# Software-pipeline placement of the deep-row stage (score, exponent, add, store) across the Vector, Scalar and GpSimd streams of a sparse graph-attention kernel

A Trainium2 kernel in raw Bass, reviewed for correctness before it was run.

## The reference

~~~python
import numpy as np
import jax
import jax.numpy as jnp
def _softmax(x, axis=-1):
    return jax.nn.softmax(x, axis=axis)
def _gelu(x):
    return jax.nn.gelu(x, approximate=True)
def _silu(x):
    return jax.nn.silu(x)
def _sigmoid(x):
    return jax.nn.sigmoid(x)
def _layernorm(x, axis=-1, eps=1e-5):
    m = jnp.mean(x, axis=axis, keepdims=True)
    v = jnp.var(x, axis=axis, keepdims=True)
    return (x - m) / jnp.sqrt(v + eps)
def _scatter_add(tgt, idx, src, axis=0):
    return tgt.at[idx].add(src)
def _segment_sum(src, seg, n):
    return jax.ops.segment_sum(src, seg, n)
kernel_name = 'mk_adj_preln_d1_adj_128_438da9'
def setup_inputs(seed: int = 0):
    np.random.seed(seed)
    _w = jnp.asarray
    def _rec_inputs():
        import jax
        import jax.numpy as jnp
        _gk = jax.random.key(seed)
        x = 0.0002279 + 0.9999 * jax.random.normal(jax.random.fold_in(_gk, 1), (8192, 128), jnp.float32)
        _a = jax.random.bernoulli(jax.random.fold_in(_gk, 2), 0.000488281, (8192, 8192))
        adj = _a.astype(jnp.int32)
        return x, adj
    x, adj = _rec_inputs()
    def _L0_gnn_setup():
        import jax, jax.numpy as jnp
        import numpy as np
        N, D = (8192, 128)
        key = jax.random.key(seed)
        k1, k2, k3 = jax.random.split(key, 3)
        adj = jax.random.randint(k1, (N, N), 0, 2, dtype=jnp.int32)
        emb = jax.random.normal(k2, (N, D), dtype=jnp.float32)
        attn = jax.random.normal(k3, (2 * D, 1), dtype=jnp.float32)
        return {'adj': adj, 'emb': emb, 'attn': attn}
    _L0_gnn_all = _L0_gnn_setup()
    _L0_gnn_in = {k: v for k, v in _L0_gnn_all.items() if k in ('attn', )}
    del _L0_gnn_all
    return {
        "x": x,
        "adj": adj,
        "L0_gnn_attn": _L0_gnn_in["attn"],
    }
def reference(x, adj, L0_gnn_attn):
    import jax
    import jax.numpy as jnp
    def _L0_gnn_ref(adj, emb, attn):
        import jax, jax.numpy as jnp
        import numpy as np
        N, D = (8192, 128)
        d = emb.shape[1]
        s_i = emb @ attn[:d]
        s_j = emb @ attn[d:]
        e = jax.nn.leaky_relu(s_i + s_j.T, negative_slope=0.2)
        neg_inf = jnp.float32(-1000000000.0)
        e = e + jnp.where(adj > 0, jnp.float32(0.0), neg_inf)
        alpha = jax.nn.softmax(e, axis=1)
        return alpha @ emb
    h = jnp.maximum(_layernorm(x, axis=-1), 0.0)
    x = x + _L0_gnn_ref(adj, h, L0_gnn_attn)
    return x
_drawn_inputs = setup_inputs
def setup_inputs(seed=0):
    import zlib
    import numpy as np
    out = dict(_drawn_inputs(seed))
    spreads = {}
    factors = {}
    for name, (base, spread) in spreads.items():
        noise = np.random.default_rng([zlib.crc32(name.encode()), seed]).standard_normal(out[name].shape)
        drawn = base * np.exp(spread * noise) if base else spread * noise
        out[name] = jnp.asarray(drawn.astype(out[name].dtype))
    for name, factor in factors.items():
        out[name] = (out[name] * factor).astype(out[name].dtype)
    return out
~~~

## The kernel before

This version passed the check below.

Parts that the change does not touch are left out, as marked.

~~~python
import concourse.bass as bass
from concourse import mybir
from contextlib import ExitStack
def graph_attention_kernel(nc: bass.Bass, x: bass.AP, adj: bass.AP, attn: bass.AP, out: bass.AP):
    fp32, bf16, i32 = mybir.dt.float32, mybir.dt.bfloat16, mybir.dt.int32
    ALU = mybir.AluOpType
    ACT = mybir.ActivationFunctionType
    AX = mybir.AxisListType
    ds = bass.ds
    P = 128
    N, D = x.shape
    TILES = N // P
    PAIRS = TILES // 2
    HALF = N // 2
    CHUNKS = 8
    WORDS = N // CHUNKS
    BANK = 512
    BANKS = WORDS // BANK
    QUARTERS = 4
    PART = WORDS // QUARTERS
    CAND = 8 * QUARTERS
    CODES = CAND * CHUNKS
    BIAS = (2 ** CHUNKS - 1) * WORDS // 2
    MANTISSA = 23
    INDEX = 10
    EXPONENT = 255 << MANTISSA
    FIRST = (127 + INDEX) * WORDS - 1
    EMPTY = WORDS - 0.5
    SKIP = float(2 ** 20)
    COLS = D + 4
    ONE, SJ, SI, ROW = D, D + 1, D + 2, D + 3
    REC = CAND + 2
    SLOTS = 12
    OWN = 4
    SEG = 8
    SEGS = PAIRS // SEG
    DEEP = 16
    CLOSING = 3
    BODY = PAIRS - CLOSING
    DEEP_PARTS = (3, 3, 3, 3, 4)
    DEEP_MIX = 6
    FAR = float(2 * N)
    MASKED = -1.0e9
    NOTHING = -1.0e30
    EPS = 1e-5
    CALM = 31.99
    XC = 4
    XT = TILES // XC
    RING = 3
    IDS = 4
    DC = 32
    DW = N // DC
    DB = DW // P
    LONE = 4
    EARLY = 23
    FIRST_STEP = EARLY + 1
    LAST = 1
    LONE_CAP = (64, 32)
    LONE_PARTS = (4, 2)
    LONE_TILES = (slice(0, 2 * EARLY), slice(2 * EARLY, TILES))
    LONE_BUFS = 3
    DEAD = 40
    table = nc.dram_tensor("h_table", [N + 1, COLS], fp32).ap()
# ... lines 64 to 68 left out
    with ctx:
        def sb(name, shape, dt):
            return ctx.enter_context(nc.sbuf_tensor(name, shape, dt))
        def pb(name, shape, dt):
            return ctx.enter_context(nc.psum_tensor(name, shape, dt))
        def sem(name):
            return ctx.enter_context(nc.semaphore(name))
# ... lines 76 to 325 left out
        FIND = 14
        FLAG = 6
        SCORE = 6
        MIX = 18
        FIND_M = 13
        SCORE_M = 4
        MIX_M = 18
        SIZING = 11
        LONE_MARK = 6
        LONE_HOT = 8
        LONE_IDS = 6
        FAR_STEPS = 11
        MIXES = {p: [p - 2] for p in range(2, PAIRS)}
# ... lines 339 to 378 left out
        def _(pool):
# ... lines 380 to 401 left out
            for c in range(CHUNKS):
                nc.gpsimd.memset(code_mask[:, c:c + 1], 2 ** c * WORDS + WORDS - 1)
            nc.gpsimd.memset(fill[:, :], SKIP)
            nc.gpsimd.memset(floor[:, :, :], EMPTY)
            nc.gpsimd.memset(fresh[:, :], 0.0)
            nc.gpsimd.iota(entry[:, :], pattern=[[1, P]], base=-int(FAR), channel_multiplier=0,
                           allow_small_or_imprecise_dtypes=True)
            nc.gpsimd.iota(tile_no[:, :], pattern=[[1, TILES]], base=1, channel_multiplier=0,
                           allow_small_or_imprecise_dtypes=True)
            nc.gpsimd.iota(row_far[:, :], pattern=[[1, TILES]], base=int(FAR), channel_multiplier=TILES,
                           allow_small_or_imprecise_dtypes=True)
            nc.gpsimd.iota(h_all[:, :, ROW], pattern=[[1, TILES]], base=1, channel_multiplier=TILES,
                           allow_small_or_imprecise_dtypes=True)
            nc.gpsimd.memset(near_m[:, :, :], 0.0)
            nc.gpsimd.memset(x_m[:, :], 0.0).then_inc(near_zeroed, 1)
            pool.wait_ge(near_zeroed, 2)
            nc.gpsimd.memset(fill[:, 0:1], float(WORDS // 2))
            nc.gpsimd.memset(fill[:, 2 * OWN:2 * OWN + 1], float(WORDS // 2))
            nc.gpsimd.memset(floor[:, 0, 0:1], -1.0)
            nc.gpsimd.memset(floor[:, 2, 0:1], -1.0)
            nc.gpsimd.memset(fresh[:, 0:1], NOTHING).then_inc(consts, 1)
            last = slice((XC - 1) * XT, TILES)
            pool.wait_ge(scaled, 2 * XC)
            for t in range((XC - 1) * XT, TILES):
                nc.gpsimd.tensor_scalar(h_all[:, t, 0:D], x_all[:, t, :], rstd[:, t:t + 1], shift[:, t:t + 1],
                                        ALU.mult, ALU.add).then_inc(pool_scaled, 1)
            pool.wait_ge(pool_scaled, XT)
            nc.gpsimd.tensor_scalar(h_all[:, last, 0:D], h_all[:, last, 0:D], 0.0, None, ALU.max).then_inc(h_last, 1)
            for c in range(XC):
                pool.wait_ge(scores_ready, 2 * c + 2)
                pool.dma_start(table_t[:, c * XT:(c + 1) * XT, :], h_all[:, c * XT:(c + 1) * XT, :]) \
                    .then_inc(table_out, 16)
            pool.wait_ge(h_mean_ready, 2)
            pool.dma_start(table[0:1, :], mean_row).then_inc(table_out, 16)
            pool.wait_ge(table_out, 16 * (XC + 1))
            last_code = pool.to_reg(N)
            last_row = pool.to_reg(N - 1)
            pool.sem_inc(far_free, 1)
            def gather_pair(p):
                pool.wait_ge(near_id_ready, p + 1)
                if p >= RING:
                    pool.wait_ge(pair_mixed, p - RING + 1)
                for k in range(SLOTS):
                    pool.indirect_dma_start(
                        out=near[:, p % RING, k, :], out_offset=None, in_=table,
                        in_offset=bass.IndirectOffsetOnAxis(ap=near_id[:, p % IDS, k:k + 1], axis=0),
                        bounds_check=last_code, oob_is_err=False).then_inc(near_in[p % RING], 16)
            def gather_m(m, slots):
                if slots[0] == 0:
                    pool.wait_ge(id_m_ready, m + 1)
                    if m > 0:
                        pool.wait_ge(mixed_m_ready, m)
                    pool.indirect_dma_start(
                        out=x_m[:, :], out_offset=None, in_=x,
                        in_offset=bass.IndirectOffsetOnAxis(ap=row_m[:, m % 2:m % 2 + 1], axis=0),
                        bounds_check=last_row, oob_is_err=False).then_inc(x_m_in, 16)
                for k in slots:
                    pool.indirect_dma_start(
                        out=near_m[:, k, :], out_offset=None, in_=table,
                        in_offset=bass.IndirectOffsetOnAxis(ap=id_m[:, k:k + 1], axis=0),
                        bounds_check=last_code, oob_is_err=False).then_inc(near_m_in, 16)
            def store_m(m):
                pool.wait_ge(mixed_m_ready, m + 1)
                for e in range(2):
                    pool.wait_ge(stored[e], 16 * (m + 1) * SEG // 2)
                pool.indirect_dma_start(
                    out=out, out_offset=bass.IndirectOffsetOnAxis(ap=row_m[:, m % 2:m % 2 + 1], axis=0),
                    in_=mixed_m[:, 0, :], in_offset=None,
                    bounds_check=last_row, oob_is_err=False).then_inc(stored_m, 16)
            def load_lone(b):
                pool.wait_ge(lone_id_ready[b], 1)
                pool.indirect_dma_start(
                    out=lone_x[b], out_offset=None, in_=x,
                    in_offset=bass.IndirectOffsetOnAxis(ap=lone_id[b][:, 0:1], axis=0),
                    bounds_check=last_row, oob_is_err=False).then_inc(lone_x_in[b], 16)
            def store_lone(b):
                pool.wait_ge(lone_out_ready[b], 1)
                for e in range(2):
                    pool.wait_ge(stored[e], 16 * (((EARLY, PAIRS)[b] + 1 - e) // 2))
                pool.indirect_dma_start(
                    out=out, out_offset=bass.IndirectOffsetOnAxis(ap=lone_id[b][:, 0:1], axis=0),
                    in_=lone_out[b], in_offset=None,
                    bounds_check=last_row, oob_is_err=False).then_inc(lone_stored[b], 16)
            for p in range(PAIRS):
                gather_pair(p)
                if p == FIRST_STEP + 2:
                    load_lone(0)
                m = p // SEG - 1
                if m >= 0 and p % SEG < len(DEEP_PARTS):
                    at = sum(DEEP_PARTS[:p % SEG])
                    gather_m(m, range(at, at + DEEP_PARTS[p % SEG]))
                if m >= 0 and p % SEG == DEEP_MIX:
                    store_m(m)
                if p == FIRST_STEP + 3 + LONE_PARTS[0] - 1:
                    store_lone(0)
            load_lone(LAST)
            gather_m(SEGS - 1, range(0, DEEP))
            pool.wait_ge(sizes_ready, 2)
            tiles = pool.value_load(far_tiles[0:1, 0:1], min_val=1, max_val=TILES)
            parts = pool.value_load(far_parts[0:1, 0:1], min_val=1, max_val=DC)
            for e in range(2):
                pool.wait_ge(stored[e], 16 * PAIRS // 2)
            with pool.Fori(0, tiles) as t:
                with pool.Fori(0, parts) as c:
                    pool.wait_ge(far_out_ready, DC * t + c + 1)
                    pool.sem_inc(pool_passed, 1)
                    pool.indirect_dma_start(
                        out=out, out_offset=bass.IndirectOffsetOnAxis(ap=far_id[:, 0:1], axis=0),
                        in_=far_out, in_offset=None,
                        bounds_check=last_row, oob_is_err=False).then_inc(far_stored, 16)
                    pool.wait_ge(far_stored, 16 * DC * t + 16 * c + 16)
                    pool.sem_inc(far_free, 1)
            store_m(SEGS - 1)
            store_lone(LAST)
            pool.wait_ge(stored_m, 16 * SEGS)
            pool.wait_ge(lone_stored[0], 16)
            pool.wait_ge(lone_stored[LAST], 16)
        @block.scalar
        def _(act):
            act.wait_ge(consts, 1)
            def sign_tile(t, halves=(0, 1)):
                for h in halves:
                    n = 2 * t + h
                    act.wait_ge(adj_in[n % 4], 16 * (n // 4) + 16)
                    if n >= 4:
                        act.wait_ge(packed, n - 3)
                    nc.scalar.activation(sign_ring[:, n % 4, :], adj_ring[:, n % 4, :], ACT.Sign, bias=half_neg[:, :],
                                         accum_out=degree[:, t, h:h + 1]).then_inc(signed, 1)
            def root_quarter(c):
                cs = slice(c * XT, (c + 1) * XT)
                act.wait_ge(setup, 8 * c + 8)
                nc.scalar.activation(rstd[:, cs], var[:, cs], ACT.Sqrt).then_inc(std_ready, 1)
            def relu_quarter(c):
                act.wait_ge(scaled, 2 * c + 2)
                for t in range(c * XT, (c + 1) * XT):
                    nc.scalar.activation(h_all[:, t, 0:D], x_all[:, t, :], ACT.Relu,
                                         bias=shift[:, t:t + 1], scale=rstd[:, t:t + 1]).then_inc(h_ready, 1)
            def exp_pair(g):
                act.wait_ge(below_ready, g + 1)
                nc.scalar.activation(weight[:, g % 2, :], below[:, g % 2, :], ACT.Exp).then_inc(weight_ready, 1)
            def exp_m(m):
                act.wait_ge(below_m_ready, m + 1)
                nc.scalar.activation(weight_m[:, :], below_m[:, :], ACT.Exp, accum_out=total_m[:, :]) \
                    .then_inc(weight_m_ready, 1)
            def write_diagonals(g):
                i = g - BODY
                act.wait_ge(weight_d_ready, i + 1)
                if i >= 2:
                    act.wait_ge(closing_ready, i - 1)
                for k in range(4 * OWN):
                    nc.scalar.activation(diagonal[:, i % 2, k, :], ident[:, :], ACT.Copy,
                                         scale=weight_d[:, i, k:k + 1]).then_inc(diagonal_ready, 1)
            def close_pair(g):
                act.wait_ge(closing_ready, g - BODY + 1)
                act.wait_ge(stored[g % 2], 16 * (g // 2))
                nc.scalar.activation(mixed[:, g % 2, :, :].rearrange("p a d -> p (a d)"), closing[g - BODY], ACT.Copy) \
                    .then_inc(pair_mixed, 1)
            def store_pair(g):
                act.wait_ge(pair_mixed, g + 1)
                act.dma_start(out_t[:, 2 * g:2 * g + 2, :], mixed[:, g % 2, :, :]).then_inc(stored[g % 2], 16)
            root_quarter(0)
            root_quarter(1)
            relu_quarter(0)
            root_quarter(2)
            root_quarter(3)
            relu_quarter(1)
            sign_tile(0)
            relu_quarter(2)
            sign_tile(1)
            def exp_lone(b, c):
                part = lone_p[b][c % len(lone_p[b])]
                act.wait_ge(lone_masked[b], c + 1)
                nc.scalar.activation(part, part, ACT.Exp).then_inc(lone_exp[b], 1)
            def exp_step(p):
                for g in MIXES.get(p, []):
                    exp_pair(g)
                m = p // SEG - 1
                if m >= 0 and p % SEG == DEEP_MIX - 1:
                    exp_m(m)
                if FIRST_STEP <= p - 1 < FIRST_STEP + LONE_PARTS[0]:
                    exp_lone(0, p - 1 - FIRST_STEP)
            for p in range(1, PAIRS):
                sign_tile(2 * p, (0,))
                exp_step(p - 1)
                sign_tile(2 * p, (1,))
                sign_tile(2 * p + 1)
            exp_step(PAIRS - 1)
            act.wait_ge(signed, 4 * PAIRS)
            write_diagonals(BODY)
            exp_pair(BODY + 1)
            close_pair(BODY)
            write_diagonals(BODY + 1)
            close_pair(BODY + 1)
            store_pair(BODY + 1)
            for c in range(LONE_PARTS[LAST]):
                exp_lone(LAST, c)
            exp_pair(BODY + 2)
            write_diagonals(BODY + 2)
            close_pair(BODY + 2)
            store_pair(BODY + 2)
            act.wait_ge(sizes_ready, 2)
            tiles = act.value_load(far_tiles[0:1, 0:1], min_val=1, max_val=TILES)
            parts = act.value_load(far_parts[0:1, 0:1], min_val=1, max_val=DC)
            with act.Fori(0, tiles) as t:
                with act.Fori(0, parts) as c:
                    act.wait_ge(far_neg_ready, DC * t + c + 1)
                    act.sem_inc(act_passed, 1)
                    nc.scalar.activation(far_p, far_masked, ACT.Exp, bias=far_neg[:, :]).then_inc(far_exp, 1)
                    nc.scalar.activation(far_scale[:, :], far_old[:, :], ACT.Exp, bias=far_neg[:, :]) \
                        .then_inc(far_exp, 1)
                    act.wait_ge(far_turned, DC * t + c + 1)
                    act.sem_inc(act_passed, 1)
                    nc.scalar.activation(far_pt, far_u, ACT.Copy).then_inc(far_pt_ready, 1)
            exp_m(SEGS - 1)
        @block.vector
        def _(dve):
            nc.vector.memset(h_all[:, :, ONE:ONE + 1], 1.0).then_inc(ones_ready, 1)
            def stats_quarter(c):
                cs = slice(c * XT, (c + 1) * XT)
                m = 8 * c
                dve.wait_ge(x_in[c], 16)
                for t in range(c * XT, (c + 1) * XT):
                    nc.vector.bn_stats(out=stats[:, t, :], in_=x_all[:, t, :]).then_inc(stat_done, 1)
                dve.wait_ge(stat_done, (c + 1) * XT)
                nc.vector.tensor_tensor(mean[:, cs], stats[:, cs, 1], stats[:, cs, 4], ALU.add).then_inc(setup, 1)
                nc.vector.tensor_tensor(gap[:, cs], stats[:, cs, 1], stats[:, cs, 4], ALU.subtract).then_inc(setup, 1)
                nc.vector.tensor_tensor(var[:, cs], stats[:, cs, 2], stats[:, cs, 5], ALU.add).then_inc(setup, 1)
                dve.wait_ge(setup, m + 3)
                nc.vector.tensor_tensor(gap[:, cs], gap[:, cs], gap[:, cs], ALU.mult).then_inc(setup, 1)
                nc.vector.tensor_scalar(mean[:, cs], mean[:, cs], 0.5, None, ALU.mult).then_inc(setup, 1)
                nc.vector.tensor_scalar(var[:, cs], var[:, cs], 1.0 / D, EPS, ALU.mult, ALU.add).then_inc(setup, 1)
                dve.wait_ge(setup, m + 6)
                nc.vector.tensor_scalar(gap[:, cs], gap[:, cs], 0.25, None, ALU.mult).then_inc(setup, 1)
                dve.wait_ge(setup, m + 7)
                nc.vector.tensor_tensor(var[:, cs], var[:, cs], gap[:, cs], ALU.add).then_inc(setup, 1)
            def scale_quarter(c):
                cs = slice(c * XT, (c + 1) * XT)
                dve.wait_ge(std_ready, c + 1)
                nc.vector.reciprocal(rstd[:, cs], rstd[:, cs]).then_inc(scaled, 1)
                dve.wait_ge(scaled, 2 * c + 1)
                nc.vector.scalar_tensor_tensor(shift[:, cs], mean[:, cs], -1.0, rstd[:, cs], ALU.mult, ALU.mult) \
                    .then_inc(scaled, 1)
            def score_quarter(c, a):
                if c == 0 and a == 0:
                    dve.wait_ge(attn_in, 16)
                    dve.wait_ge(near_zeroed, 1)
                if c < XC - 1:
                    dve.wait_ge(h_ready, (c + 1) * XT)
                else:
                    dve.wait_ge(h_last, 1)
                if c > 0:
                    dve.wait_ge(scores_ready, 2 * c + a - 1)
                prods = products[:, a * XT * D:(a + 1) * XT * D].rearrange("p (t d) -> p t d", d=D)
                nc.vector.tensor_tensor(
                    prods, h_all[:, c * XT:(c + 1) * XT, 0:D],
                    attn_b[:, a * D:(a + 1) * D].unsqueeze(1).broadcast_to([P, XT, D]), ALU.mult) \
                    .then_inc(products_ready, 1)
                dve.wait_ge(products_ready, 2 * c + a + 1)
                nc.vector.tensor_reduce(h_all[:, c * XT:(c + 1) * XT, (SI, SJ)[a]], prods, AX.X, ALU.add) \
                    .then_inc(scores_ready, 1)
            def max_tile(t):
                p = t // 2
                dve.wait_ge(packed, 2 * t + 2)
                if t % 2 == 0 and p >= 2:
                    dve.wait_ge(listed, p - 1)
                for q in range(QUARTERS):
# ... lines 668 to 714 left out
            def flag_pair(p):
# ... lines 716 to 735 left out
                nc.vector.tensor_scalar(flag[:, p % 2, :], listable[:, ts], 0.0, None, ALU.is_lt) \
                    .then_inc(flagging, 1)
                if p % SEG == 0:
                    nc.vector.memset(prior[:, p % 2, 0:1], 0.0).then_inc(flagging, 1)
                else:
# ... lines 741 to 809 left out
            def add_pair(g):
# ... lines 811 to 826 left out
                for k in range(own):
                    for a in range(2):
# ... lines 829 to 833 left out
                        ins = nc.vector.scalar_tensor_tensor(
                            acc, near[:, e, slot, 0:D], weight_n[:, a * own + k:a * own + k + 1], base,
                            ALU.mult, ALU.add)
                        final = k == own - 1 and a == 1
                        ins.then_inc(pair_mixed if final else mixing, 1)
                        done += 1
# ... lines 840 to 851 left out
            def find_deep(m):
                f = FIND_M * m
                dve.wait_ge(listed, SEG * m + SEG)
                if m > 1:
                    dve.wait_ge(stored_m, 16 * (m - 1))
# ... lines 857 to 888 left out
                nc.vector.tensor_tensor(id_m[:, :], offset_m[:, :], absent_m[:, :], ALU.add).then_inc(id_m_ready, 1)
            def score_deep(m):
                s = SCORE_M * m
                dve.wait_ge(near_m_in, 16 * DEEP * (m + 1))
# ... lines 893 to 1013 left out
                if c == 0:
                    dve.wait_ge(lone[b], LONE_MARK + LONE_HOT + LONE_IDS)
                dve.wait_ge(lone_masking[b], 2 * c + 2)
                nc.vector.scalar_tensor_tensor(tiled, tiled, MASKED, lone_max[b].unsqueeze(1).broadcast_to(form),
                                               ALU.add, ALU.subtract).then_inc(lone_masked[b], 1)
            def lone_add(c):
                n = LONE_MARK + LONE_HOT + LONE_IDS
                acc = lone_acc[0:LONE_CAP[0], :]
                dve.wait_ge(lone_summed[0], c + 1)
                if c == 0:
                    nc.vector.tensor_copy(acc, lone_sum[0]).then_inc(lone[0], 1)
                else:
                    dve.wait_ge(lone[0], n + c)
                    nc.vector.tensor_tensor(acc, acc, lone_sum[0], ALU.add).then_inc(lone[0], 1)
            def lone_end(b):
                n = LONE_MARK + LONE_HOT + LONE_IDS + (LONE_PARTS[0], 0)[b]
                e = LONE_CAP[b]
                total = (lone_acc[0:e, :], lone_sum[b])[b]
                if b == 0:
                    dve.wait_ge(lone[0], n)
                else:
                    dve.wait_ge(lone_summed[b], LONE_PARTS[b])
                nc.vector.reciprocal(lone_inv[b][0:e, :], total[:, ONE:ONE + 1]).then_inc(lone[b], 1)
                dve.wait_ge(lone_x_in[b], 16)
                dve.wait_ge(lone[b], n + 1)
                nc.vector.scalar_tensor_tensor(lone_out[b][0:e, :], total[:, 0:D], lone_inv[b][0:e, 0:1],
                                               lone_x[b][0:e, :], ALU.mult, ALU.add).then_inc(lone_out_ready[b], 1)
            def lone_begin(p):
                if 0 <= p - FIRST_STEP - 3 < LONE_PARTS[0]:
                    lone_add(p - FIRST_STEP - 3)
                if p == FIRST_STEP + 3 + LONE_PARTS[0] - 1:
                    lone_end(0)
            def lone_step(p):
                if p == FIRST_STEP - 2:
                    lone_mark(0)
                if p == FIRST_STEP - 1:
                    lone_compact(0)
                if p == FIRST_STEP:
                    lone_bounds(0)
            def lone_close(p):
                if 0 <= p - FIRST_STEP < LONE_PARTS[0]:
                    lone_part(0, p - FIRST_STEP)
            stats_quarter(0)
            stats_quarter(1)
            scale_quarter(0)
            scale_quarter(1)
            stats_quarter(2)
            stats_quarter(3)
            scale_quarter(2)
            scale_quarter(3)
            for c in range(XC):
                for a in range(2):
                    score_quarter(c, a)
            dve.wait_ge(scores_ready, 2 * XC)
            nc.vector.tensor_reduce(extreme[:, 0:1], h_all[:, :, SJ], AX.X, ALU.max).then_inc(extreme_ready, 1)
            nc.vector.tensor_reduce(extreme[:, 1:2], h_all[:, :, SJ], AX.X, ALU.min, negate=True) \
                .then_inc(extreme_ready, 1)
            dve.wait_ge(h_summed, 1)
            nc.vector.memset(mean_row[:, D:COLS], 0.0).then_inc(h_mean_ready, 1)
            nc.vector.tensor_scalar(mean_row[:, 0:D], listing[0:1, 0:D], 1.0 / N, None, ALU.mult) \
                .then_inc(h_mean_ready, 1)
            dve.wait_ge(consts, 4)
            max_tile(0)
            dve.wait_ge(extreme_turned, 1)
            nc.vector.tensor_reduce(extreme_t[:, :], rank[0:2, 0:P], AX.X, ALU.max).then_inc(extreme_t_ready, 1)
            max_tile(1)
            find_pair(0)
            dve.wait_ge(extreme_spread, 1)
            nc.vector.tensor_scalar(most[:, :], rank[:, 128:129], -1.0, CALM, ALU.mult, ALU.add) \
                .then_inc(bounds_ready, 1)
            nc.vector.tensor_scalar(least_si[:, :], rank[:, 129:130], 1.0, -5.0 * CALM, ALU.mult, ALU.add) \
                .then_inc(bounds_ready, 1)
            nc.vector.tensor_copy(top_sj[:, :], rank[:, 128:129]).then_inc(bounds_ready, 1)
            dve.wait_ge(bounds_ready, 3)
            nc.vector.tensor_scalar(above[:, :], h_all[:, :, SI], most[:, 0:1], None, ALU.is_gt) \
                .then_inc(bounds_ready, 1)
            dve.wait_ge(bounds_ready, 4)
            nc.vector.scalar_tensor_tensor(wild[:, :], h_all[:, :, SI], least_si[:, 0:1], above[:, :],
                                           ALU.is_lt, ALU.max).then_inc(bounds_ready, 1)
            flag_pair(0)
            for p in range(1, PAIRS):
                mixes = MIXES.get(p, [])
                m = p // SEG - 1
                lone_begin(p)
                if m >= 0 and p % SEG == DEEP_MIX:
                    add_deep(m)
                max_tile(2 * p)
                for g in mixes:
                    score_pair(g)
                key_pair(p - 1)
                max_tile(2 * p + 1)
                find_pair(p)
                flag_pair(p)
                if m >= 0 and p % SEG == 0:
                    find_deep(m)
                if p == PAIRS - 1:
                    lone_mark(LAST)
                    key_pair(p)
                    weigh_pair(BODY)
                    lone_compact(LAST)
                    score_pair(BODY + 1)
                    find_deep(SEGS - 1)
                    weigh_pair(BODY + 1)
                    mark_severe()
                    lone_bounds(LAST)
                    for c in range(LONE_PARTS[LAST]):
                        lone_part(LAST, c)
                    size_loop()
                    dve.sem_inc(far_used, 1)
                    break
                lone_step(p)
                for g in mixes:
                    add_pair(g)
                if m >= 0 and p % SEG == DEEP_MIX - 1:
                    score_deep(m)
                lone_close(p)
            score_pair(BODY + 2)
            weigh_pair(BODY + 2)
            dve.wait_ge(sizes_ready, 2)
            tiles = dve.value_load(far_tiles[0:1, 0:1], min_val=1, max_val=TILES)
            parts = dve.value_load(far_parts[0:1, 0:1], min_val=1, max_val=DC)
            dve.wait_ge(sizing, SIZING)
            with dve.Fori(0, tiles) as t:
                with dve.Fori(0, parts) as c:
                    def step(k):
                        dve.wait_ge(far_step, FAR_STEPS * DC * t + FAR_STEPS * c + k)
                        dve.sem_inc(dve_passed, 1)
                    dve.wait_ge(far_free, DC * t + c + 1)
                    dve.sem_inc(dve_passed, 1)
                    dve.wait_ge(far_h_in, 16 * DC * t + 16 * c + 16)
                    dve.sem_inc(dve_passed, 1)
                    nc.vector.tensor_scalar(far_sj[:, :], far_h[:, :, SJ], 0.0, None, ALU.add) \
                        .then_inc(far_own_ready, 1)
                    nc.vector.tensor_scalar(far_si[:, :], h_all[:, ds(t, 1), SI], 0.0, None, ALU.add) \
                        .then_inc(far_step, 1)
                    nc.vector.tensor_scalar(far_id[:, :], far_rows[:, ds(t, 1)], 0.0, None, ALU.add) \
                        .then_inc(far_step, 1)
                    nc.vector.tensor_scalar(far_old[:, :], far_run[:, :], fresh[:, ds(c, 1)], None, ALU.add) \
                        .then_inc(far_step, 1)
                    dve.wait_ge(far_adj_in, 16 * DC * t + 16 * c + 16)
                    dve.sem_inc(dve_passed, 1)
                    nc.vector.tensor_scalar(far_pen, far_adj, 0.0, MASKED, ALU.is_le, ALU.mult).then_inc(far_masked_out, 1)
                    step(3)
                    dve.wait_ge(far_spread, DC * t + c + 1)
                    dve.sem_inc(dve_passed, 1)
                    nc.vector.tensor_scalar(far_raw, far_t, far_si[:, 0:1], None, ALU.add).then_inc(far_step, 1)
                    step(4)
                    nc.vector.scalar_tensor_tensor(far_leaky, far_raw, 0.2, far_raw, ALU.mult, ALU.max) \
                        .then_inc(far_step, 1)
                    step(5)
                    dve.wait_ge(far_masked_out, DC * t + c + 1)
                    dve.sem_inc(dve_passed, 1)
                    nc.vector.tensor_tensor(far_masked, far_leaky, far_pen, ALU.add).then_inc(far_step, 1)
                    step(6)
                    nc.vector.tensor_reduce(far_part[:, :], far_masked, AX.X, ALU.max).then_inc(far_step, 1)
                    step(7)
                    nc.vector.tensor_tensor(far_new[:, :], far_part[:, :], far_old[:, :], ALU.max).then_inc(far_step, 1)
                    step(8)
                    nc.vector.tensor_scalar(far_neg[:, :], far_new[:, :], -1.0, None, ALU.mult) \
                        .then_inc(far_neg_ready, 1)
                    nc.vector.tensor_scalar(far_run[:, :], far_new[:, :], 0.0, None, ALU.add).then_inc(far_step, 1)
                    dve.wait_ge(far_summed, DC * t + c + 1)
                    dve.sem_inc(far_used, 1)
                    nc.vector.scalar_tensor_tensor(far_acc, far_acc, far_scale[:, 0:1], far_sum,
                                                   ALU.mult, ALU.add).then_inc(far_step, 1)
                    step(10)
                    nc.vector.reciprocal(far_inv[:, :], far_acc[:, ONE:ONE + 1]).then_inc(far_step, 1)
                    step(11)
                    dve.wait_ge(far_x_in, 16 * DC * t + 16 * c + 16)
                    dve.sem_inc(dve_passed, 1)
                    nc.vector.scalar_tensor_tensor(far_out, far_acc[:, 0:D], far_inv[:, 0:1], far_x,
                                                   ALU.mult, ALU.add).then_inc(far_out_ready, 1)
            score_deep(SEGS - 1)
            add_deep(SEGS - 1)
            lone_end(LAST)
        @block.tensor
        def _(pe):
            pe.wait_ge(consts, 3)
            def sum_quarter(c):
                if c < XC - 1:
                    pe.wait_ge(h_ready, (c + 1) * XT)
                else:
                    pe.wait_ge(h_last, 1)
                for t in range(c * XT, (c + 1) * XT):
                    last = nc.tensor.matmul(listing[0:1, 0:D], h_all[:, t, ONE:ONE + 1], h_all[:, t, 0:D],
                                            start=(t == 0), stop=(t == TILES - 1))
                if c == XC - 1:
                    last.then_inc(h_summed, 1)
            def pack_tile(t):
                at = words[t % 3]
                if t >= 3:
                    pe.wait_ge(maxed, t - 2)
                for k in range(BANKS):
                    nc.tensor.matmul(at[:, k * BANK:(k + 1) * BANK], place_w[:, :],
                                     place[:, k * BANK:(k + 1) * BANK], start=True, stop=False)
                for c in range(CHUNKS):
                    h, o = c // (CHUNKS // 2), (c % (CHUNKS // 2)) * WORDS
                    n = 2 * t + h
                    if c % (CHUNKS // 2) == 0:
# ... lines 1213 to 1233 left out
            def list_pair(p):
                pe.wait_ge(hot_ready, 2 * p + 2)
                if p % SEG == 0 and p > 0:
                    pe.wait_ge(find_m, FIND_M * (p // SEG))
                for a in range(2):
                    last = nc.tensor.matmul(listing[:, 0:REC], one_hot[:, p % 2, a, :], cand[:, p % 2, a, :],
                                            start=(p % SEG == 0 and a == 0), stop=(p % SEG == SEG - 1 and a == 1))
                last.then_inc(listed, 1)
            def mix_pair(g):
# ... lines 1243 to 1272 left out
            def lone_matmuls(b, c):
# ... lines 1274 to 1276 left out
                pe.wait_ge(lone_exp[b], c + 1)
                if b == 0 and c > 0:
                    pe.wait_ge(lone[b], LONE_MARK + LONE_HOT + LONE_IDS + c)
                first, final = b == 0 or c == 0, b == 0 or c == LONE_PARTS[b] - 1
                for k in range(lt):
                    last = nc.tensor.matmul(lone_sum[b], part[:, k * e:(k + 1) * e], h_all[:, c * lt + k, 0:ONE + 1],
                                            start=(first and k == 0), stop=(final and k == lt - 1))
                last.then_inc(lone_summed[b], 1)
            pe.wait_ge(ones_ready, 1)
# ... lines 1286 to 1355 left out
_INS = ['x', 'adj', 'L0_gnn_attn']
_OUTS = [((8192, 128), 'float32')]
def kernel(**inputs):
# ... lines 1359 to 1364 left out
    for name in _INS:
        a = _np.ascontiguousarray(inputs[name])
        arrays[f"in_{name}_dram"] = a
        args.append(nc.dram_tensor(f"in_{name}_dram", a.shape, _mybir.dt.from_np(a.dtype), kind="ExternalInput").ap())
    for i, (shape, dtype) in enumerate(_OUTS):
        dt = _mybir.dt.from_np(_np.dtype(dtype))
        args.append(nc.dram_tensor(f"out_{i}_dram", shape, dt, kind="ExternalOutput").ap())
# ... lines 1372 to 1375 left out
~~~

## The change

Rows with too many neighbours for the per-pair slots are handled once per segment of eight pairs by the stages `score_deep`, `exp_m`, `add_deep` and `store_m`. The change runs these stages later: scoring moves into pair 6 of the following segment, right behind `score_pair`. The exponent follows in the Scalar step for pair 6, the weighted add opens pair 7, and the scatter goes out just before pair 7's gathers. The sixteen gathers thus get longer to land before the Vector engine needs them, and the arithmetic and all semaphore counts stay the same.

~~~diff
--- before.py
+++ after.py
@@ -482,17 +482,17 @@
                     out=out, out_offset=bass.IndirectOffsetOnAxis(ap=lone_id[b][:, 0:1], axis=0),
                     in_=lone_out[b], in_offset=None,
                     bounds_check=last_row, oob_is_err=False).then_inc(lone_stored[b], 16)
             for p in range(PAIRS):
+                if p >= SEG and p % SEG == DEEP_MIX + 1:
+                    store_m(p // SEG - 1)
                 gather_pair(p)
                 if p == FIRST_STEP + 2:
                     load_lone(0)
                 m = p // SEG - 1
                 if m >= 0 and p % SEG < len(DEEP_PARTS):
                     at = sum(DEEP_PARTS[:p % SEG])
                     gather_m(m, range(at, at + DEEP_PARTS[p % SEG]))
-                if m >= 0 and p % SEG == DEEP_MIX:
-                    store_m(m)
                 if p == FIRST_STEP + 3 + LONE_PARTS[0] - 1:
                     store_lone(0)
             load_lone(LAST)
             gather_m(SEGS - 1, range(0, DEEP))
@@ -575,9 +575,9 @@
             def exp_step(p):
                 for g in MIXES.get(p, []):
                     exp_pair(g)
                 m = p // SEG - 1
-                if m >= 0 and p % SEG == DEEP_MIX - 1:
+                if m >= 0 and p % SEG == DEEP_MIX:
                     exp_m(m)
                 if FIRST_STEP <= p - 1 < FIRST_STEP + LONE_PARTS[0]:
                     exp_lone(0, p - 1 - FIRST_STEP)
             for p in range(1, PAIRS):
@@ -1094,13 +1094,15 @@
             for p in range(1, PAIRS):
                 mixes = MIXES.get(p, [])
                 m = p // SEG - 1
                 lone_begin(p)
-                if m >= 0 and p % SEG == DEEP_MIX:
+                if m >= 0 and p % SEG == DEEP_MIX + 1:
                     add_deep(m)
                 max_tile(2 * p)
                 for g in mixes:
                     score_pair(g)
+                if m >= 0 and p % SEG == DEEP_MIX:
+                    score_deep(m)
                 key_pair(p - 1)
                 max_tile(2 * p + 1)
                 find_pair(p)
                 flag_pair(p)
@@ -1123,10 +1125,8 @@
                     break
                 lone_step(p)
                 for g in mixes:
                     add_pair(g)
-                if m >= 0 and p % SEG == DEEP_MIX - 1:
-                    score_deep(m)
                 lone_close(p)
             score_pair(BODY + 2)
             weigh_pair(BODY + 2)
             dve.wait_ge(sizes_ready, 2)
~~~

## The check

The check is the build for the chip, then a run in the instruction-level simulator with its race detector on. The run must end, and the outputs must be finite and agree with the reference within bounds. The ways it can end:

A. it passes
B. a data race: two accesses to the same memory (SBUF, PSUM or DRAM) that nothing orders, a PSUM bank conflict among them
C. a semaphore race: a wait that different increments can meet, or an increment or clear that is not ordered with a wait and can change what the wait sees
D. deadlock or hang: instructions wait on each other for ever, whether the build finds the cycle, the simulator stops, or the run times out
E. NaN or inf turns up in an output or on the way
F. wrong values: finite, but they differ from the reference by more than the check allows
G. a read of memory that was never written or still holds another tile's data, or an access out of bounds
H. the build refuses the kernel: no space, an operand or instruction that the hardware rules do not allow, or a check of the builder such as low-precision accumulation
I. the chip stops the program with an error

## The review, before the run

**Trips.** `PAIRS` is 32 and `SEG` is 8, so the loop handles m = 0, 1, 2. `score_deep` now runs at p = 14, 22, 30 and `add_deep` at p = 15, 23, 31. On GpSimd, `store_m(p // SEG - 1)` runs at p = 15, 23, 31. `exp_step(q)` runs `exp_m` for q = 14, 22, 30, which are Scalar iterations 15, 23, 31. Each stage still runs once per m. The last `add_deep` sits at the top of p = 31, before the `break`. m = 3 keeps its tail code on all three engines.

**Deadlock, Vector against GpSimd.** `score_deep(m)` waits `near_m_in >= 16 * DEEP * (m + 1)`. The last gathers are issued in GpSimd iteration 8(m+1)+4, behind `gather_pair`, which needs `near_id_ready`. From the visible order this comes from `find_pair(p)`, so it is supplied in Vector iteration 8(m+1)+4, two before the new wait. The `pair_mixed` wait there covers pairs up to p-3, added in iteration p-1.

**Deadlock, Vector against Scalar.** This is the tightest loop. `add_deep(m)` at the top of p (p % 8 = 7) needs `exp_m(m)`, which follows `sign_tile(2 * p, (0,))` and `exp_pair(p - 3)`.
- The sign needs `packed >= 4p-3`, the first half of tile 2p-2. That pack needs `maxed >= 2p-4`, reached in Vector iteration p-3.
- `exp_pair(p - 3)` needs `score_pair(p - 3)`, which is in Vector iteration p-1.
- `exp_m` needs `score_deep(m)`, also in iteration p-1.

The old `max_tile(2 * p)` already needed the whole of `exp_step(p - 1)`, because the second sign half follows it. Whatever earlier Tensor or Sync work these signs depend on was therefore already satisfiable at this point.

**GpSimd order.** `store_m` after `gather_pair(6)` and `store_m` before `gather_pair(7)` are the same place in the stream, with one exception. At p = 30, `store_lone(0)` now precedes `store_m(2)`. `store_lone(0)` needs `lone_end(0)`, at the top of Vector iteration 30, so it cannot block. The two scatters were not ordered by a wait before either. Their segments overlap (tiles 0–45 against pairs 16–23), so a row in both lists would matter. The constants and `mean_row` suggest that lone rows have no neighbours and deep rows have many, which makes the sets disjoint. The selection code is not shown.

**Buffers.**
- `near_m`, `x_m`: the next gathers wait `mixed_m_ready >= m`, eight pairs later; safe.
- `id_m`: `find_deep(m + 1)` rewrites it after `score_deep(m)` has waited for every gather. For m = 2 this is p = 30 against p = 31; safe.
- `row_m`: two slots. `find_deep(3)` at p = 31 waits `stored_m >= 32`, so `store_m(1)` has drained.
- `below_m`, `weight_m`, `total_m`: `score_deep(m + 1)` still follows `add_deep(m)` on the Vector engine, and `exp_m(m + 1)` waits on `below_m_ready`.
- `mixed_m`: the wait inside `add_deep` is not shown, but writer and scatter keep their order.
- `listing`: `list_pair` waits `find_m`, which is not moved.

**Semaphores.** The visible counts are per m (`SCORE_M * m`, `m + 1`), and increments keep their order in each stream. `store_m(2)` needs both `stored` counts at 192, which is pairs 0–23, mixed by iteration 25. Each `stored[e]` has one store in flight, since `mixed[:, g % 2]` is reused only behind it.

**Numerics and rules.** No operand, shape, dtype or instruction changes, so values and build legality are as before.

**Least trust.** The hidden bodies of `score_deep` and `add_deep` deserve the least. A scratch tile shared with `score_pair`, `key_pair` or the lone code would now be touched in a different order. The `_m` names and separate counters argue against it. The swapped scatters at p = 30–31 come next.

Chances: A 91%, B 3%, C 1%, D 2%, E 0.5%, F 1%, G 0.5%, H 0.5%, I 0.5%.

Forecast: A

## The result

The version passed the check. It also gave the right result on a Trainium2 chip.

## An earlier try

An earlier version of this change failed with a data race:

~~~text
RaceCondition: Single-core race (core 0)
READ(score_m) without proper synchronization with prior op WRITE(score_m) which is DVE instruction #947, but this READ is only synchronized with DVE instructions through #945.
Prior Instruction I-3420 : DVE TensorScalarPtr wait:S[near_m_in]>=256 out=[dt.float32@score_m_set:[[16, 128], [1, 16]]] in=[dt.float32@near_m_set+129:[[2112, 128], [132, 16]], dt.float32@si_m_set:[[1, 128], [1, 1]]] op0=AluOpType.add reverse0=False op1=AluOpType.bypass reverse1=False apply_transpose=False is_tensor_scalar_addr=False is_scalar_tensor_tensor=False is_tensor_tensor_scan=False negate_second_output=False  update:S[scoring_m]++1
Current Instruction I-3422 : DVE TensorScalarPtr wait:S[scoring_m]>=1 out=[dt.float32@valid_m_set:[[16, 128], [1, 16]]] in=[dt.float32@unused_m_set:[[16, 128], [1, 16]], -1000000000000000000000000000000, dt.float32@score_m_set:[[16, 128], [1, 16]]] op0=AluOpType.mult reverse0=False op1=AluOpType.add reverse1=False apply_transpose=False is_tensor_scalar_addr=False is_scalar_tensor_tensor=True is_tensor_tensor_scan=False negate_second_output=False  update:S[scoring_m]++1
~~~

From that version to this one:

~~~diff
--- before.py
+++ after.py
@@ -1120,20 +1120,18 @@
                     lone_bounds(LAST)
                     for c in range(LONE_PARTS[LAST]):
                         lone_part(LAST, c)
                     size_loop()
                     dve.sem_inc(far_used, 1)
                     break
                 lone_step(p)
                 for g in mixes:
                     add_pair(g)
-                if m >= 0 and p % SEG == DEEP_MIX - 1:
-                    score_deep(m)
                 lone_close(p)
             score_pair(BODY + 2)
             weigh_pair(BODY + 2)
             dve.wait_ge(sizes_ready, 2)
             tiles = dve.value_load(far_tiles[0:1, 0:1], min_val=1, max_val=TILES)
             parts = dve.value_load(far_parts[0:1, 0:1], min_val=1, max_val=DC)
             dve.wait_ge(sizing, SIZING)
             with dve.Fori(0, tiles) as t:
                 with dve.Fori(0, parts) as c:
~~~

## Which parts matter

Each of these was run through the same check:

- the change without its part at lines 486 to 486 (from `gather_pair(p)`) of the kernel before: deadlocked ("DeadlockException: Deadlock detected! / simulate(): machine quiescent with 53 timeline(s) still parked — deadlock: /   core 0 I-1522: parked on SemWait { wait: SyncWait { sync_type: semaphore, id: 144, ant_name: Some("below_ready"), wait_mode: sem_ge_imm, wait_value: Some(22), wait_reg: None }, receive_overhead_ns: 8 }")
- the change without its part at lines 493 to 494 (from `if m >= 0 and p % SEG == DEEP_MIX:`) of the kernel before: failed with a data race ("RaceCondition: Single-core race (core 0) / WRITE(out_0_dram) without proper synchronization with prior op WRITE(out_0_dram) that updates stored_m to 16, but this WRITE only waited on stored_m >= 0. Both are SDMA packets (numbered per (queue, engine) ring, over the whole run, in the order their producers registered them): prior is packet #202 on SWDGE queue 0 (qPoolDynamic) engine 0; current is packet #203 on SWDGE queue 0 (qPoolDynamic) engine 0: same ring (engine 0), but no packet from #202 up to (not including) #203 carries DMB or WB, and a bit on the ")
- the change without its part at lines 579 to 579 (from `if m >= 0 and p % SEG == DEEP_MIX - 1:`) of the kernel before: deadlocked ("DeadlockException: Deadlock detected! / simulate(): machine quiescent with 23 timeline(s) still parked — deadlock: /   core 0 I-1392: parked on DeviceAcquire { device: Engine { engine: Activation, component: WAIT_STAGE }, role: OTHER, parts: DeviceParts { mask: 65535, mode: 0 } }")

## Why

**Once per segment.** The visible waits in the deep stage name absolute counts per `m`, so they order work only if each stage runs exactly once for each `m`. After the change `score_deep` runs at Vector trips 14, 22 and 30, and `add_deep` at 15, 23 and 31. `exp_m` runs in `exp_step` 14, 22 and 30, and `store_m` at GpSimd trips 15, 23 and 31.

The earlier try shows the first way to break this. It kept the old call under `DEEP_MIX - 1` as well, so `score_deep(0)` ran at the end of trip 13 and again in trip 14. The failing write waits `near_m_in>=256`, which is m = 0. On the second call `scoring_m>=1` had already been met by the first, so it no longer ordered the read of `score_m` behind the fresh write. Instructions on one engine still needed that wait.

The run that kept the old `store_m` shows the same slip on DMAs. The old place, after `gather_pair(14)`, and the new one, before `gather_pair(15)`, are neighbours. The reported packets are #202 and #203, the second waiting only `stored_m >= 0`. Two scatters to `out` had nothing between them.

With no `store_m` in the loop, `stored_m` never rises. The printed wait in `find_deep(2)`, trip 24, needs 16 and could not be met. The report shows Scalar waiting for `below_ready` 22, that is `exp_pair(21)`, whose `score_pair(21)` stands in Vector trip 23. Vector therefore appears to stop before that point. A wait in `add_deep(1)`, at the top of trip 23, would fit, but its body is left out.

**The Vector and Scalar interleaving.** Scalar trip 15 runs `sign_tile(30, (0,))`, then `exp_step(14)`, then `sign_tile(30, (1,))`. `add_deep(0)` opens Vector trip 15 and needs `exp_m(0)` from that step.
- The first sign half is n = 60 and needs `packed >= 57`, the first half of tile 28.
- Packing tile 28 needs `maxed >= 26`, reached by `max_tile(25)` in Vector trip 12.
- `exp_pair(12)` and `exp_m(0)` need `score_pair(12)` and `score_deep(0)`, both in Vector trip 14.

None of these stands behind `add_deep(0)`, so the loop is open.

The run with the old `exp_m` line closes it. Then `exp_m(0)` is in `exp_step(13)`, Scalar trip 14, before `sign_tile(28, (1,))`. Its input `score_deep(0)` stands in Vector trip 14 behind `max_tile(28)`, which waits `packed >= 58`, the second half of tile 28. That half needs the sign Scalar has not reached. The run deadlocked; its message names only an Activation resource, so this path comes from the code.

Leaving `add_deep` at the top of trip 14 would put it before `score_deep(0)` in its own stream. If `add_deep` waits for `exp_m`, as its role implies, that would hang too (not run; its body is left out).

**Buffers.** `gather_m(1)` refills `near_m` at GpSimd trip 16 behind `mixed_m_ready >= 1`, set by `add_deep(0)` in Vector trip 15. `find_deep(1)` rewrites `id_m` at trip 16, after `score_deep(0)` has waited for all sixteen gathers. For m = 3, `find_deep(3)` at trip 31 follows `score_deep(2)` at trip 30 and `add_deep(2)`.

**Not settled.** The bodies of `score_deep` and `add_deep` are left out. The swap of `store_lone(0)` and `store_m(2)` passed, but the row selection that would keep them disjoint is not shown. No timing is given.

## On a chip

The version also gave the right result on a Trainium2 chip. That run does not by itself prove that `store_lone(0)` and `store_m(2)` never touch one row. The Trainium skill's page "DMA: Bandwidth & Descriptors" says that sharing a queue or engine does not order two DMAs, and no printed wait orders these two, so safety rests on disjoint rows, which the printed code does not show.

## The review in hindsight

The forecast of A was right. Two steps decided it. "Each stage still runs once per m" is the property that the earlier try and the run with the old `store_m` kept both broke. The other is the Vector against Scalar order: `exp_m` needs `score_deep(m)` from iteration p-1, and `max_tile(2 * p)` needs the whole of `exp_step(p - 1)`. That order is what separates this placement from the run with the old `exp_m` line, which deadlocked; the count from `packed >= 4p-3` through `maxed >= 2p-4` shows only that the first sign half is not behind `add_deep(m)`.

The claim that the old and new `store_m` places coincide was borne out by adjacent packet numbers #202 and #203.

One statement is loose: the refill of `near_m` was called "eight pairs later". Eight pairs is the distance between gathers. Measured from the last reader, the margin is now one trip: `add_deep(0)` in Vector trip 15, `gather_m(1)` in GpSimd trip 16. The wait `mixed_m_ready >= m` orders the refill behind `add_deep` whatever the distance, so the conclusion stands.

## What to carry to other kernels

When a stage moves within hand-synchronised loops, check that each engine's part has moved, that the old call is gone, and that every stage still runs once per count. A repeated stage can find its absolute waits already met and race; a missing one can leave later waits unmet. Then place producer and consumer inside the trip on both engines, because one trip too early on one engine can close a cycle through unrelated work queued behind it.
